# A change to a kernel

A Trainium2 kernel in Tile for eight cores. Each change is traced through the code before it is run; then its result is given, and at the end why.

## The inputs

From the reference program:

~~~python
kernel_name = 'mk_xattn_ffn_d1_seqx_r4_3042fd'
~~~

The reference program's inputs, by name, type and shape, before any split over the cores:

~~~text
x: bfloat16 [4, 512, 512]
ctx_2048: bfloat16 [4, 512, 512]
L0_ffn_Wr: bfloat16 [512, 8]
L0_ffn_Wg: bfloat16 [8, 512, 512]
L0_ffn_Wu: bfloat16 [8, 512, 512]
L0_ffn_Wd: bfloat16 [8, 512, 512]
~~~

## The kernel

This version passes the check below.

~~~python
from concourse import mybir, bass
from concourse.libnrt import (
    TRN2_NUM_CORES_PER_NODE,
    PhysicalAddress,
    get_dma_mask_from_physical,
    logical_to_physical_core_id,
)
from concourse.masks import make_identity
F = mybir.dt.float32
B = mybir.dt.bfloat16
U32 = mybir.dt.uint32
I32 = mybir.dt.int32
A = mybir.AluOpType
AF = mybir.ActivationFunctionType
X = mybir.AxisListType.X
C1 = 52
KC = 24576.0
def core_rank(phys, node):
    return [logical_to_physical_core_id(c, node, trn_type="TRN2") for c in range(TRN2_NUM_CORES_PER_NODE)].index(phys)
def route(phys, node, rank):
    me = core_rank(phys, node)
    dst = logical_to_physical_core_id(me - me % 8 + rank, node, trn_type="TRN2")
    return PhysicalAddress.from_phys(dst), get_dma_mask_from_physical(phys, dst)
def arms_needed():
    n = TRN2_NUM_CORES_PER_NODE
    maps = [[logical_to_physical_core_id(c, node, trn_type="TRN2") for c in range(n)] for node in range(4)]
    if all(m == maps[0] for m in maps):
        return n
    return 2 * n if maps[0] == maps[2] and maps[1] == maps[3] else 4 * n
def input_shard_spec():
    return {
        "x": (("core_a", "core_b"), "hbm", None),
        "ctx_2048": (("core_a", "core_b"), "hbm", None),
    }
def kernel(tc, ins, outs):
    nc = tc.nc
    out = outs[0]
    groups = [list(range(8))]
    with tc.sbuf_pool(name="sb", bufs=1) as sb, tc.psum_pool(name="ps", bufs=2) as pp:
        every = sb.tile([128, 2, 8, 2, 256], B, name="every")
        cx = [sb.tile([128, 2, n], B, name="cx%d" % n) for n in (512, 528)]
        ident = sb.tile([128, 128], B, name="ident")
        make_identity(nc, ident[:])
        nc.vector.memset(every[:, 0, 1:8].rearrange("p b c d -> p (b c d)").bitcast(F), 0.0)
        nc.gpsimd.memset(every[:, 1, 1:8].rearrange("p b c d -> p (b c d)").bitcast(F), 0.0)
        with tc.collective(replica_groups=groups, shared_outs=[every[:], cx[0][:], cx[1][:]], sems=10) as cc:
            with tc.manual_schedule():
                program(tc, ins, out, sb, pp, cc, every, cx, ident)
def program(tc, ins, out, sb, pp, cc, every, cx, ident):
        nc = tc.nc
        V, S, G, T = nc.vector, nc.scalar, nc.gpsimd, nc.tensor
        POOL = mybir.EngineType.Pool
        def psum(tag, shape, dt=F):
            return pp.tile(shape, dt, name="p" + tag, tag=tag)
        def warm(n, tag="mm"):
            p = psum(tag, [128, 512])
            for i in range(n):
                T.matmul(p[:], zf[:, 0:128], zf[:], start=True, stop=True)
        xb = sb.tile([128, 2, 512], B, name="xb")
        cb = sb.tile([128, 2, 512], B, name="cb")
        wr = sb.tile([128, 4, 9], B, name="wr")
        wg = sb.tile([128, 8, 4, 512], B, name="wg")
        wu = sb.tile([128, 8, 4, 512], B, name="wu")
        wd = sb.tile([128, 8, 4, 512], B, name="wd")
        for n in range(2):
            nc.sync.dma_start(out=cb[:, n], in_=ins["ctx_2048"][0, n * 128:n * 128 + 128])
        nc.sync.dma_start(out=xb[:], in_=ins["x"][0].rearrange("(a p) d -> p a d", p=128))
        nc.sync.dma_start(out=wr[:, :, 0:8], in_=ins["L0_ffn_Wr"][:].rearrange("(k p) e -> p k e", p=128))
        def load_gu(e):
            a = nc.sync.dma_start(out=wg[:, e], in_=ins["L0_ffn_Wg"][e].rearrange("(k p) f -> p k f", p=128))
            nc.sync.dma_start(out=wu[:, e], in_=ins["L0_ffn_Wu"][e].rearrange("(k p) f -> p k f", p=128))
            return a
        load_gu(0)
        load_gu(1)
        S.preload_act_table(AF.Sqrt)
        eps = sb.tile([128, 1], F, name="eps")
        V.memset(eps[:], 1e-5)
        zf = sb.tile([128, 512], B, name="zf")
        V.memset(zf[:], 0.0)
        sc9 = sb.tile([128, 2, 9], F, name="sc9")
        V.memset(sc9[:], 1.0)
        ones = sb.tile([128, 128], B, name="ones")
        G.memset(ones[:], 1.0)
        G.memset(wr[:, :, 8:9], 1.0)
        um = sb.tile([128, 128], B, name="um")
        G.affine_select(um[:], ones[:], [[1, 128]], A.is_gt, 0.0, base=0, channel_multiplier=-1)
        G.affine_select(um[:], um[:], [[1, 128]], A.not_equal, -128.0, base=0, channel_multiplier=-1)
        iop = sb.tile([128, 64], F, name="iop")
        G.iota(iop[:], [[1, 64]], base=-128, channel_multiplier=0, allow_small_or_imprecise_dtypes=True)
        G.memset(iop[:, C1:64], 4096.0)
        io8 = sb.tile([128, 8], F, name="io8")
        G.iota(io8[:], [[1, 8]], base=0, channel_multiplier=0, allow_small_or_imprecise_dtypes=True)
        sid = sb.tile([128, 1], F, name="sid")
        for h in range(2):
            G.iota(sid[64 * h:64 * h + 64], [[0, 1]], base=-128, channel_multiplier=1, allow_small_or_imprecise_dtypes=True)
            G.affine_select(sid[64 * h:64 * h + 64], sid[64 * h:64 * h + 64], [[0, 1]], A.is_ge, 4096.0,
                            base=C1 - 1, channel_multiplier=-1)
        hT = sb.tile([128, 8, 4, 2, 64], B, name="hT")
        warm(3)
        cam = sb.tile([128, 8], B, name="cam")
        st = sb.tile([128, 2, 6], F, name="st")
        mv = sb.tile([128, 2, 2], F, name="mv")
        nm1 = sb.tile([128, 2], F, name="nm1")
        sd1 = sb.tile([128, 2], F, name="sd1")
        rs1 = sb.tile([128, 2], F, name="rs1")
        xc = sb.tile([128, 2, 512], F, name="xc")
        cmx = sb.tile([8, 1], F, name="cmx")
        cdg = sb.tile([8, 8], B, name="cdg")
        csafe = sb.tile([128, 8], F, name="csafe")
        cs1 = sb.tile([128, 8], F, name="cs1")
        own = sb.tile([128, 1040], B, name="own")
        cdq0 = own[:, 1024:1040].bitcast(F)
        csum = sb.tile([128, 8], F, name="csum")
        xT = sb.tile([128, 4, 2, 128], B, name="xT")
        cmT = psum("g", [8, 128], B)
        cbp = psum("g", [128, 8])
        csp = psum("u", [128, 8])
        pxT = psum("u", [128, 4, 2, 128], B)
        for n in range(2):
            V.tensor_reduce(cam[:, 4 * n:4 * n + 4], cb[:, n].rearrange("p (k c) -> p k c", k=4), X, A.max,
                            apply_absolute_value=True)
        T.transpose(cmT[:], cam[:], ident[:])
        for k in range(4):
            for i in range(2):
                T.transpose(pxT[:, k, i], xb[:, i, k * 128:k * 128 + 128], ident[:])
        S.copy(xT[:, 0:2], pxT[:, 0:2])
        V.bn_stats(st[:, 0], xb[:, 0])
        V.tensor_reduce(cmx[:], cmT[:], X, A.max)
        V.bn_aggr(mv[:, 0], st[:, 0])
        V.tensor_scalar(cdg[:], ident[0:8, 0:8], cmx[:], None, A.mult)
        T.matmul(cbp[:], ones[0:8, :], cdg[:], start=True, stop=True)
        V.tensor_scalar(nm1[:, 0:1], mv[:, 0, 0:1], -1.0, None, A.mult)
        G.tensor_scalar(xc[:, 0], xb[:, 0], nm1[:, 0:1], 1.0, A.add, A.mult)
        V.bn_stats(st[:, 1], xb[:, 1])
        V.tensor_scalar(csafe[:], cbp[:], 1e-6, None, A.max)
        V.bn_aggr(mv[:, 1], st[:, 1])
        V.reciprocal(cs1[:], csafe[:])
        V.tensor_scalar(nm1[:, 1:2], mv[:, 1, 0:1], -1.0, None, A.mult)
        G.tensor_scalar(xc[:, 1], xb[:, 1], nm1[:, 1:2], 1.0, A.add, A.mult)
        V.tensor_scalar(cs1[:], cs1[:], 448.0, None, A.mult)
        S.activation(sd1[:], mv[:, :, 1], AF.Sqrt, bias=eps[:], scale=1.0)
        V.tensor_scalar(cdq0, csafe[:], 1.0 / 448.0, None, A.mult)
        V.reciprocal(rs1[:], sd1[:])
        for k in range(4):
            T.matmul(csp[:], ones[:], wr[:, k, 0:8], start=(k == 0), stop=(k == 3))
        warm(12)
        cq = sb.tile([128, 2, 2, 2, 128], F, name="cq")
        ct = sb.tile([128, 2, 512], B, name="ct")
        cd = sb.tile([128, 2, 512], B, name="cd")
        xq = sb.tile([128, 2, 4, 128], F, name="xq")
        xt = sb.tile([128, 2, 512], B, name="xt")
        xd = sb.tile([128, 2, 512], B, name="xd")
        xr = sb.tile([128, 2, 4, 128], B, name="xr")
        xv = sb.tile([128, 2, 4, 128], B, name="xv")
        xam = sb.tile([128, 2, 4], F, name="xam")
        xsafe = sb.tile([128, 2, 4], F, name="xsafe")
        xs1 = sb.tile([128, 2, 4], F, name="xs1")
        co = [own[:, 512 * h:512 * h + 512] for h in range(2)]
        cqf = [cq[:, h].rearrange("p a b c -> p (a b c)") for h in range(2)]
        xqf = [xq[:, h].rearrange("p b c -> p (b c)") for h in range(2)]
        xrf = [xr[:, h].rearrange("p b c -> p (b c)") for h in range(2)]
        rsb = rs1[:].unsqueeze(2).broadcast_to([128, 2, 4])
        def scale_act(o, i, s):
            S.activation(o, i, AF.Copy, scale=s)
        def scale_pool(o, i, s):
            G.tensor_scalar(o, i, s, 1.0, A.mult, A.mult)
        def times17(t, q):
            G.tensor_scalar(t, q, 17.0, 1.0, A.mult, A.mult)
        def absmax(i):
            V.tensor_reduce(xam[:, i], xc[:, i].rearrange("p (k c) -> p k c", k=4), X, A.max, apply_absolute_value=True)
        def rest(d, q, t):
            V.tensor_tensor(d, q, t, A.subtract)
        def join(r, t, d):
            V.tensor_tensor(r, t, d, A.add)
        def floor_ulp(r):
            return V.tensor_scalar(r, r, KC, KC, A.add, A.subtract)
        def cquant(h):
            for n in range(2):
                for kk in range(2):
                    k = 2 * h + kk
                    scale_act(cq[:, h, n, kk], cb[:, n, k * 128:k * 128 + 128], cs1[:, n * 4 + k:n * 4 + k + 1])
        cquant(1)
        times17(ct[:, 1], cqf[1])
        cquant(0)
        times17(ct[:, 0], cqf[0])
        absmax(0)
        absmax(1)
        V.tensor_tensor(xsafe[:], xam[:], rsb, A.mult)
        V.tensor_copy(csum[:], csp[:])
        V.tensor_scalar(xsafe[:], xsafe[:], 1e-4, None, A.max)
        rest(cd[:, 1], cqf[1], ct[:, 1])
        V.reciprocal(xs1[:], xsafe[:])
        join(co[1], ct[:, 1], cd[:, 1])
        V.scalar_tensor_tensor(xs1[:], xs1[:], 448.0, rsb, A.mult, A.mult)
        floor_ulp(co[1])
        rest(cd[:, 0], cqf[0], ct[:, 0])
        V.tensor_scalar(sc9[:, :, 0:8].rearrange("p a (k h) -> p a k h", h=2),
                        xsafe[:].unsqueeze(3).broadcast_to([128, 2, 4, 2]), 1.0 / 448.0, None, A.mult)
        join(co[0], ct[:, 0], cd[:, 0])
        last_round = floor_ulp(co[0])
        for i in range(2):
            for k in range(4):
                scale_act(xq[:, i, k], xc[:, i, k * 128:k * 128 + 128], xs1[:, i, k:k + 1])
        V.tensor_scalar(xt[:, 0], xqf[0], 17.0, None, A.mult)
        S.activation(xt[:, 1], xqf[1], AF.Copy, scale=17.0)
        S.copy(xT[:, 2:4], pxT[:, 2:4])
        parts = ((1, slice(512, 1040)), (0, slice(0, 512)))
        for arm in tc.SwitchCoreId([POOL], n=arms_needed()):
            phys = int(arm) % TRN2_NUM_CORES_PER_NODE
            rank = arm.logical % 8
            for n, part in parts:
                for to in (rank ^ 1, rank):
                    pa, mask = route(phys, arm.node_id_4, to)
                    cc.remote_dma(cx[n][:, rank % 2], own[:, part], remote_sem=cc.sems[8 + n], pid=pa.pnc,
                                  routing_id=pa.rid, dma_engine_mask=mask)
        for n, part in parts:
            cc.wait_inc(cc.sems[8 + n], 32, acquire=[cx[n][:]])
        gate = load_gu(2)
        tc.add_manual_dep(gate.ins, last_round.ins.name,
                          mybir.DependencyInfo(mybir.DependencyClass.Sync, mybir.DependencyReason.DATA),
                          reason="the swap goes first")
        for e in range(3, 8):
            load_gu(e)
        for j in range(2):
            for e in range(8):
                nc.sync.dma_start(
                    out=wd[:, e, :, j * 256:(j + 1) * 256],
                    in_=ins["L0_ffn_Wd"][e, :, j * 256:(j + 1) * 256].rearrange("(k p) f -> p k f", p=128))
        cdqk = sb.tile([128, 4, 4], F, name="cdqk")
        mw = sb.tile([128, 4, 4, 9], F, name="mw")
        ms = sb.tile([128, 4, 9], F, name="ms")
        mhl = sb.tile([128, 4, 2, 9], B, name="mhl")
        wqT = sb.tile([128, 4, 4, 128], B, name="wqT")
        xrT = sb.tile([128, 4, 2, 128], B, name="xrT")
        xvT = sb.tile([128, 4, 2, 128], B, name="xvT")
        mp = psum("g", [128, 4, 4, 9])
        KS = (2, 3, 0, 1)
        def cblk(k, n):
            at = (n % 2) * 256 + (k % 2) * 128
            return cx[k // 2][:, n // 2, at:at + 128]
        cps = {}
        def cturn(k, tag):
            cps[k] = psum(tag, [128, 4, 128], B)
            for n in range(4):
                T.transpose(cps[k][:, n], cblk(k, n), ident[:])
        def cevac(k, eng):
            if eng is V:
                V.tensor_tensor(wqT[:, k], cps[k][:], cdqk[:, k].unsqueeze(2).broadcast_to([128, 4, 128]), A.mult)
            else:
                for n in range(4):
                    scale_act(wqT[:, k, n], cps[k][:, n], cdqk[:, k, n:n + 1])
        def turn(dst, src, i, tag, eng):
            p = psum(tag, [128, 4, 128], B)
            for k in range(4):
                T.transpose(p[:, k], src[:, i, k], ident[:])
            if eng is V:
                V.tensor_copy(dst[:, :, i], p[:])
            else:
                S.copy(dst[:, :, i], p[:])
        def project(k):
            for n in range(4):
                T.matmul(mp[:, k, n], cblk(k, n), wr[:, n], start=True, stop=True)
        warm(3)
        project(2)
        project(3)
        cturn(2, "tp")
        cturn(3, "tp")
        warm(1)
        project(0)
        project(1)
        warm(4)
        rest(xd[:, 0], xqf[0], xt[:, 0])
        for a in range(2):
            V.tensor_copy(cdqk[:, :, 2 * a:2 * a + 2],
                          cx[1][:, a, 512:528].bitcast(F).rearrange("p (n k) -> p k n", k=4))
        join(xrf[0], xt[:, 0], xd[:, 0])
        rest(xd[:, 1], xqf[1], xt[:, 1])
        floor_ulp(xrf[0])
        join(xrf[1], xt[:, 1], xd[:, 1])
        V.tensor_tensor(mw[:], mp[:], cdqk[:].unsqueeze(3).broadcast_to([128, 4, 4, 9]), A.mult)
        floor_ulp(xrf[1])
        V.tensor_reduce(ms[:], mw[:].rearrange("p k n e -> p k e n"), X, A.add)
        for i in range(2):
            for k in range(4):
                scale_pool(xv[:, i, k], xr[:, i, k], sc9[:, i, 2 * k:2 * k + 1])
        cevac(2, S)
        turn(xrT, xr, 0, "u", S)
        cevac(3, S)
        V.tensor_copy(mhl[:, :, 0], ms[:])
        rp = psum("g", [128, 2, 9, 9])
        for i in range(2):
            for k in range(4):
                T.matmul(rp[:, i, 8], xT[:, k, i], wr[:, k], start=(k == 0), stop=(k == 3))
        warm(1)
        turn(xrT, xr, 1, "u", V)
        V.tensor_tensor(mhl[:, :, 1], ms[:], mhl[:, :, 0], A.subtract)
        turn(xvT, xv, 0, "u", S)
        cturn(0, "tp")
        for i in range(2):
            for k in range(4):
                T.matmul(rp[:, i, 2 * k:2 * k + 2], xrT[:, k, i], mhl[:, k], start=True, stop=True)
        cevac(0, S)
        cturn(1, "tp")
        turn(xvT, xv, 1, "u", S)
        aps = [psum("mm", [128, 512]) for i in range(2)]
        def attn(i):
            T.matmul(aps[i][:], ident[:], xb[:, i], start=True, stop=False)
            for n, k in enumerate(KS):
                T.matmul(aps[i][:], xvT[:, k, i], wqT[:, k].rearrange("p a b -> p (a b)"), start=False, stop=(n == 3))
        zs = sb.tile([128, 2, 9, 9], F, name="zs")
        V.tensor_tensor(zs[:], rp[:], sc9[:].unsqueeze(3).broadcast_to([128, 2, 9, 9]), A.mult)
        raw = sb.tile([128, 2, 9], F, name="raw")
        V.tensor_reduce(raw[:], zs[:].rearrange("p a g e -> p a e g"), X, A.add)
        cevac(1, V)
        nmean = sb.tile([128, 2], F, name="nmean")
        V.tensor_scalar(nmean[:], raw[:, :, 8], -1.0 / 512, None, A.mult)
        z = sb.tile([128, 2, 8], F, name="z")
        top = sb.tile([128, 2, 8], F, name="top")
        idx = sb.tile([128, 2, 8], U32, name="idx")
        for i in range(2):
            V.scalar_tensor_tensor(z[:, i], csum[:], nmean[:, i:i + 1], raw[:, i, 0:8], A.mult, A.add)
        for i in range(2):
            V.max(top[:, i], z[:, i])
        for i in range(2):
            V.max_index(idx[:, i], top[:, i], z[:, i])
        idf = sb.tile([128, 2, 2], F, name="idf")
        V.tensor_copy(idf[:], idx[:, :, 0:2])
        m12 = sb.tile([128, 2, 2, 8], F, name="m12")
        for j in range(2):
            V.tensor_tensor(m12[:, j], io8[:].unsqueeze(1).broadcast_to([128, 2, 8]),
                            idf[:, :, j].unsqueeze(2).broadcast_to([128, 2, 8]), A.is_equal)
        mk = sb.tile([128, 2, 8], B, name="mk")
        V.tensor_tensor(mk[:], m12[:, 0], m12[:, 1], A.add)
        pos = psum("g", [128, 2, 8])
        most = sb.tile([128, 1], I32, name="most")
        load = psum("u", [128, 2, 8])
        attn(0)
        attn(1)
        T.matmul(pos[:], um[:], mk[:], start=True, stop=True)
        T.matmul(load[:], ones[:], mk[:], start=True, stop=True)
        warm(9, "tp")
        x2 = sb.tile([128, 2, 512], F, name="x2")
        x2n = sb.tile([128, 2, 512], B, name="x2n")
        st2 = sb.tile([128, 2, 6], F, name="st2")
        mv2 = sb.tile([128, 2, 2], F, name="mv2")
        sd2 = sb.tile([128, 2], F, name="sd2")
        rs2 = sb.tile([128, 2], F, name="rs2")
        nm2 = sb.tile([128, 2], F, name="nm2")
        pm = sb.tile([128, 2, 8, C1], B, name="pm")
        pt = sb.tile([128, 2, 4, 128], B, name="pt")
        for i in range(2):
            S.copy(x2[:, i], aps[i][:])
        V.bn_stats(st2[:, 0], aps[0][:])
        V.tensor_tensor(pm[:, 0], iop[:, 0:C1].unsqueeze(1).broadcast_to([128, 8, C1]),
                        pos[:, 0].unsqueeze(2).broadcast_to([128, 8, C1]), A.is_equal)
        V.tensor_reduce(most[:], load[:].rearrange("p a e -> p (a e)"), X, A.max)
        V.bn_stats(st2[:, 1], aps[1][:])
        for i in range(2):
            V.bn_aggr(mv2[:, i], st2[:, i])
        S.activation(sd2[:], mv2[:, :, 1], AF.Sqrt, bias=eps[:], scale=1.0)
        V.tensor_tensor(pm[:, 1], iop[:, 0:C1].unsqueeze(1).broadcast_to([128, 8, C1]),
                        pos[:, 1].unsqueeze(2).broadcast_to([128, 8, C1]), A.is_equal)
        V.reciprocal(rs2[:], sd2[:])
        V.scalar_tensor_tensor(nm2[:], mv2[:, :, 0], -1.0, rs2[:], A.mult, A.mult)
        for i in range(2):
            V.tensor_scalar(x2n[:, i], x2[:, i], rs2[:, i:i + 1], nm2[:, i:i + 1], A.mult, A.add)
        S.preload_act_table(AF.Silu)
        wsl = sb.tile([128, 8], F, name="wsl")
        G.memset(wsl[:], 0.0)
        G.memset(hT[:, :, :, :, C1:64], 0.0)
        mrs = []
        for i in range(2):
            mr = sb.tile([128, 4, 2, 64], B, name="mr%d" % i)
            mk3 = mk[:, i].rearrange("p (a b) -> p a b", b=2)
            for h in range(2):
                G.tensor_copy(mr[:, :, h], mk3[:, :, h if i == 0 else 1 - h].unsqueeze(2).broadcast_to([128, 4, 64]))
            mrs.append(mr)
        xg = sb.tile([128, 4, 4, 4, C1], B, name="xg")
        gp = {}
        def gather(a):
            for i in range(2):
                for k in range(4):
                    if k % 2 == 0:
                        gp[i, k // 2] = psum(("tp", "mm")[i], [128, 2, 4, C1])
                    T.matmul(gp[i, k // 2][:, k % 2], x2n[:, i, k * 128:k * 128 + 128], pm[:, i, 4 * a:4 * a + 4],
                             start=True, stop=True)
                for k in range(4):
                    at = (slice(0, 4, 3), slice(1, 3))[i]
                    (S.copy if (k // 2 + i) % 2 == 0 else V.tensor_copy)(
                        xg[:, k, 2 * a:2 * a + 2, at],
                        gp[i, k // 2][:, k % 2].rearrange("p (a b) c -> p a b c", b=2))
        gap = sb.tile([128, 2], F, name="gap")
        th = sb.tile([128, 2], F, name="th")
        w12 = sb.tile([128, 2, 2], F, name="w12")
        wm = sb.tile([128, 2, 2, 8], F, name="wm")
        wts = sb.tile([128, 2, 8], B, name="wts")
        def route_weights():
            V.tensor_tensor(gap[:], top[:, :, 0], top[:, :, 1], A.subtract)
            V.scalar_tensor_tensor(gap[:], gap[:], 0.5, rs2[:], A.mult, A.mult)
            S.activation(th[:], gap[:], AF.Tanh)
            V.tensor_scalar(w12[:, 0], th[:], 0.5, 0.5, A.mult, A.add)
            V.tensor_scalar(w12[:, 1], th[:], -0.5, 0.5, A.mult, A.add)
            V.tensor_tensor(wm[:], m12[:], w12[:].unsqueeze(3).broadcast_to([128, 2, 2, 8]), A.mult)
            V.tensor_tensor(wts[:], wm[:, 0], wm[:, 1], A.add)
        def slot_weights():
            wsp = psum("mm", [128, 8])
            for e in range(8):
                for h in range(2):
                    i = h if e % 2 == 0 else 1 - h
                    T.matmul(wsp[64 * h:64 * h + C1, e:e + 1], pm[:, i, e], wts[:, i, e:e + 1], start=True, stop=True)
            for h in range(2):
                V.tensor_copy(wsl[64 * h:64 * h + C1], wsp[64 * h:64 * h + C1])
        def return_map(i):
            ptp = psum("mm", [128, 4, 128])
            for q in range(4):
                T.matmul(ptp[:, q], mrs[i][:, q].rearrange("p a b -> p (a b)"), um[:], start=True, stop=True)
            V.tensor_scalar(pt[:, i], ptp[:], sid[:], None, A.is_equal)
        yp = sb.tile([128, 2, 4, 2, 256], B, name="yp")
        def gate_up(e):
            pr, par = e // 2, e % 2
            pg = psum("g", [128, 4, 2 * C1])
            pu = psum("u", [128, 4, 2 * C1])
            for w, p in ((wg, pg), (wu, pu)):
                for f in range(4):
                    for k in range(4):
                        T.matmul(p[:, f], w[:, e, k, f * 128:f * 128 + 128],
                                 xg[:, k, pr, 2 * par:2 * par + 2].rearrange("p a b -> p (a b)"),
                                 start=(k == 0), stop=(k == 3))
            sg = sb.tile([128, 4, 2 * C1], B, name="sg", bufs=2)
            S.activation(sg[:], pg[:], AF.Silu)
            V.tensor_tensor(hT[:, e, :, :, 0:C1], pu[:].rearrange("p f (a b) -> p f a b", a=2),
                            sg[:].rearrange("p f (a b) -> p f a b", a=2), A.mult)
        def down(j, e):
            pr, par = e // 2, e % 2
            py = psum(("g", "u", "tp")[e % 3], [128, 256])
            for f in range(4):
                T.matmul(py[:], hT[:, e, f].rearrange("p a b -> p (a b)"), wd[:, e, f, j * 256:j * 256 + 256],
                         start=(f == 0), stop=(f == 3))
            for p, at in ((slice(0, 64), par), (slice(64, 128), 1 - par)):
                if e % 2:
                    V.tensor_scalar(yp[p, j, pr, at], py[p], wsl[p, e:e + 1], None, A.mult)
                else:
                    S.activation(yp[p, j, pr, at], py[p], AF.Copy, scale=wsl[p, e:e + 1])
        def combine(j, dst):
            po = [psum("mm", [128, 256]) for i in range(2)]
            for qs in ((0, 1, 2), (3,)):
                for i in range(2):
                    for q in qs:
                        T.matmul(po[i][:], pt[:, i, q], yp[:, j, q, i], start=(q == 0), stop=(q == 3))
            for i in range(2):
                V.tensor_tensor(dst(j, i), po[i][:], x2[:, i, j * 256:j * 256 + 256], A.add)
        REST = 128 - C1
        deepest = nc.values_load(most[0:1, 0:1], min_val=0, max_val=128)
        def spill():
            iox = sb.tile([128, REST], F, name="iox")
            G.iota(iox[:], [[1, REST]], base=C1 - 128, channel_multiplier=0, allow_small_or_imprecise_dtypes=True)
            sp = sb.tile([128, 16], F, name="spos")
            px = sb.tile([128, REST], B, name="px")
            pxt = sb.tile([128, 128], B, name="pxt")
            xe = sb.tile([128, 4, REST], B, name="xe")
            he = sb.tile([128, 4, REST], B, name="he")
            se = sb.tile([128, 4, REST], B, name="se")
            ye = sb.tile([128, 512], B, name="ye")
            we = sb.tile([128, 1], F, name="we")
            at = psum("g", [128, 16])
            T.matmul(at[:], um[:], mk[:].rearrange("p a e -> p (a e)"), start=True, stop=True)
            V.tensor_copy(sp[:], at[:])
            route_weights()
            with tc.For_i(0, 2, 1) as i:
                with tc.For_i(0, 8, 1) as e:
                    V.tensor_scalar(px[:], iox[:], sp[:, bass.ds(i * 8 + e, 1)], None, A.is_equal)
                    tg = psum("tp", [128, 4, REST])
                    for k in range(4):
                        T.matmul(tg[:, k], x2n[:, bass.ds(i, 1), k * 128:k * 128 + 128].rearrange("p a c -> p (a c)"),
                                 px[:], start=True, stop=True)
                    V.tensor_copy(xe[:], tg[:])
                    tp = psum("mm", [128, 128], B)
                    T.transpose(tp[0:REST], px[:], ident[:])
                    V.tensor_copy(pxt[0:REST], tp[0:REST])
                    tw = psum("mm", [128, 1])
                    T.matmul(tw[0:REST], px[:], wts[:, bass.ds(i, 1), bass.ds(e, 1)].rearrange("p a e -> p (a e)"),
                             start=True, stop=True)
                    V.tensor_copy(we[0:REST], tw[0:REST])
                    pg = psum("g", [128, 4, REST])
                    pu = psum("u", [128, 4, REST])
                    for w, p in ((wg, pg), (wu, pu)):
                        for f in range(4):
                            for k in range(4):
                                T.matmul(p[:, f], w[:, bass.ds(e, 1), k, f * 128:f * 128 + 128].rearrange(
                                    "p a c -> p (a c)"), xe[:, k], start=(k == 0), stop=(k == 3))
                    S.activation(se[:], pg[:], AF.Silu)
                    V.tensor_tensor(he[:], pu[:], se[:], A.mult)
                    ty = psum("tp", [128, 512])
                    for f in range(4):
                        T.matmul(ty[0:REST], he[:, f], wd[:, bass.ds(e, 1), f].rearrange("p a c -> p (a c)"),
                                 start=(f == 0), stop=(f == 3))
                    S.activation(ye[0:REST], ty[0:REST], AF.Copy, scale=we[0:REST])
                    to = psum("mm", [128, 512])
                    T.matmul(to[:], pxt[0:REST], ye[0:REST], start=True, stop=True)
                    mine = x2[:, bass.ds(i, 1)].rearrange("p a c -> p (a c)")
                    V.tensor_tensor(mine, to[:], mine, A.add)
        gather(0)
        with tc.If(deepest > C1):
            spill()
        for e in range(8):
            gate_up(e)
            if e == 0:
                gather(1)
            elif e == 2:
                route_weights()
            elif e == 4:
                slot_weights()
            elif e > 5:
                return_map(e - 6)
        of = out[:].flatten_outer_dims().rearrange("(r a p) d -> p r a d", r=8, p=128)
        pieces = [(slice(64 * h, 64 * h + 64), a) for a in range(2) for h in range(2)]
        def collect(j):
            for arm in tc.SwitchCoreId([POOL], n=arms_needed()):
                phys = int(arm) % TRN2_NUM_CORES_PER_NODE
                rank = arm.logical % 8
                if rank:
                    pa, mask = route(phys, arm.node_id_4, 0)
                    for n, (h, a) in enumerate(pieces):
                        cc.remote_dma(every[h, j, rank, a], every[h, j, 0, a], remote_sem=cc.sems[4 * j + n], pid=pa.pnc,
                                      routing_id=pa.rid, dma_engine_mask=mask)
                else:
                    cc.wait_entry_barrier(synchronizes=[every[:, j]])
                    n = 0
                    for r in range(1, 8):
                        src = logical_to_physical_core_id(arm.logical + r, arm.node_id_4, trn_type="TRN2")
                        n += bin(get_dma_mask_from_physical(src, phys)).count("1")
                    for m, (h, a) in enumerate(pieces):
                        cc.wait_inc(cc.sems[4 * j + m], n, acquire=[every[h, j, 1:8, a]])
            cols = slice(j * 256, j * 256 + 256)
            nc.sync.dma_start(out=of[:, 0, :, cols], in_=every[:, j, 0])
            for h, a in pieces:
                nc.sync.dma_start(out=of[h, 1:8, a, cols], in_=every[h, j, 1:8, a])
        for e in range(8):
            down(0, e)
        down(1, 0)
        combine(0, lambda j, i: every[:, j, 0, i])
        collect(0)
        for e in range(1, 8):
            down(1, e)
        combine(1, lambda j, i: every[:, j, 0, i])
        collect(1)
~~~

## The check

Each version is built for the chip and then run in the instruction-level simulator with its race detector on. The run must end, and the outputs must be finite and agree with the reference within bounds. A version can fail by a data race, a semaphore race, a deadlock, NaN or inf, wrong values, a read of memory that it has not written, or a refusal by the build. The simulator fills memory that was never written with NaN and refuses most reads of bytes that still belong to an earlier tile. Tile gives a tile its slot at its first write; tiles of one tag take their slots in the order in which the code first writes them, while other ready work may be reordered; a deadlock over slots is found when the kernel is built. The race detector takes semaphore waits and drains, with what follows from them, as order. Queue order serves between TensorE's matmuls and transposes, except in the row-tile case below; on another engine it does not order a compute instruction's write after an earlier compute instruction's read, whatever the distance. It also counts as data races, when nothing orders them, two engines on one PSUM bank and 32-partition quadrant, reads included; two matmuls from different row tiles of one tiling mode into one bank and quadrant; and two Pool instructions in which different Q7 cores both read or both write the same 16 partitions, the cores being counted from each operand's start partition. A wait on an engine's compute instruction covers its earlier compute instructions. Most reads of SBUF or PSUM bytes last written under another tensor's name are refused, padding included.

## Change 1, to the kernel above

~~~diff
--- before.py
+++ after.py
@@ -72,9 +72,7 @@
             return a
         load_gu(0)
         load_gu(1)
-        S.preload_act_table(AF.Sqrt)
-        eps = sb.tile([128, 1], F, name="eps")
-        V.memset(eps[:], 1e-5)
+        S.preload_act_table(AF.Silu)
         zf = sb.tile([128, 512], B, name="zf")
         V.memset(zf[:], 0.0)
         sc9 = sb.tile([128, 2, 9], F, name="sc9")
@@ -97,11 +95,15 @@
                             base=C1 - 1, channel_multiplier=-1)
         hT = sb.tile([128, 8, 4, 2, 64], B, name="hT")
         warm(3)
+        mhalf = sb.tile([128, 2], F, name="mhalf")
+        G.memset(mhalf[:], -0.5)
+        def rsqrt(o, var):
+            G.tensor_scalar(o, var, 1e-5, 1.0, A.add, A.mult)
+            G.tensor_tensor(o, o, mhalf[:, 0:o.shape[1]], A.pow)
         cam = sb.tile([128, 8], B, name="cam")
         st = sb.tile([128, 2, 6], F, name="st")
         mv = sb.tile([128, 2, 2], F, name="mv")
         nm1 = sb.tile([128, 2], F, name="nm1")
-        sd1 = sb.tile([128, 2], F, name="sd1")
         rs1 = sb.tile([128, 2], F, name="rs1")
         xc = sb.tile([128, 2, 512], F, name="xc")
         cmx = sb.tile([8, 1], F, name="cmx")
@@ -138,9 +140,8 @@
         V.tensor_scalar(nm1[:, 1:2], mv[:, 1, 0:1], -1.0, None, A.mult)
         G.tensor_scalar(xc[:, 1], xb[:, 1], nm1[:, 1:2], 1.0, A.add, A.mult)
         V.tensor_scalar(cs1[:], cs1[:], 448.0, None, A.mult)
-        S.activation(sd1[:], mv[:, :, 1], AF.Sqrt, bias=eps[:], scale=1.0)
         V.tensor_scalar(cdq0, csafe[:], 1.0 / 448.0, None, A.mult)
-        V.reciprocal(rs1[:], sd1[:])
+        rsqrt(rs1[:], mv[:, :, 1])
         for k in range(4):
             T.matmul(csp[:], ones[:], wr[:, k, 0:8], start=(k == 0), stop=(k == 3))
         warm(12)
@@ -179,10 +180,14 @@
                 for kk in range(2):
                     k = 2 * h + kk
                     scale_act(cq[:, h, n, kk], cb[:, n, k * 128:k * 128 + 128], cs1[:, n * 4 + k:n * 4 + k + 1])
+        def rest_pool(d, q, t):
+            G.tensor_tensor(d, q, t, A.subtract)
         cquant(1)
         times17(ct[:, 1], cqf[1])
         cquant(0)
         times17(ct[:, 0], cqf[0])
+        rest_pool(cd[:, 0], cqf[0], ct[:, 0])
+        S.copy(xT[:, 2:4], pxT[:, 2:4])
         absmax(0)
         absmax(1)
         V.tensor_tensor(xsafe[:], xam[:], rsb, A.mult)
@@ -193,7 +198,6 @@
         join(co[1], ct[:, 1], cd[:, 1])
         V.scalar_tensor_tensor(xs1[:], xs1[:], 448.0, rsb, A.mult, A.mult)
         floor_ulp(co[1])
-        rest(cd[:, 0], cqf[0], ct[:, 0])
         V.tensor_scalar(sc9[:, :, 0:8].rearrange("p a (k h) -> p a k h", h=2),
                         xsafe[:].unsqueeze(3).broadcast_to([128, 2, 4, 2]), 1.0 / 448.0, None, A.mult)
         join(co[0], ct[:, 0], cd[:, 0])
@@ -201,9 +205,8 @@
         for i in range(2):
             for k in range(4):
                 scale_act(xq[:, i, k], xc[:, i, k * 128:k * 128 + 128], xs1[:, i, k:k + 1])
-        V.tensor_scalar(xt[:, 0], xqf[0], 17.0, None, A.mult)
-        S.activation(xt[:, 1], xqf[1], AF.Copy, scale=17.0)
-        S.copy(xT[:, 2:4], pxT[:, 2:4])
+        for i in range(2):
+            V.tensor_scalar(xt[:, i], xqf[i], 17.0, None, A.mult)
         parts = ((1, slice(512, 1040)), (0, slice(0, 512)))
         for arm in tc.SwitchCoreId([POOL], n=arms_needed()):
             phys = int(arm) % TRN2_NUM_CORES_PER_NODE
@@ -260,58 +263,62 @@
         def project(k):
             for n in range(4):
                 T.matmul(mp[:, k, n], cblk(k, n), wr[:, n], start=True, stop=True)
-        warm(3)
+        aps = [psum("mm", [128, 512]) for i in range(2)]
+        def attn(i, ks):
+            for k in ks:
+                T.matmul(aps[i][:], xvT[:, k, i], wqT[:, k].rearrange("p a b -> p (a b)"), start=False,
+                         stop=(k == KS[3]))
+        warm(3, "u")
         project(2)
         project(3)
         cturn(2, "tp")
         cturn(3, "tp")
-        warm(1)
+        warm(1, "u")
         project(0)
         project(1)
-        warm(4)
+        rest_pool(xd[:, 1], xqf[1], xt[:, 1])
         rest(xd[:, 0], xqf[0], xt[:, 0])
         for a in range(2):
             V.tensor_copy(cdqk[:, :, 2 * a:2 * a + 2],
                           cx[1][:, a, 512:528].bitcast(F).rearrange("p (n k) -> p k n", k=4))
         join(xrf[0], xt[:, 0], xd[:, 0])
-        rest(xd[:, 1], xqf[1], xt[:, 1])
         floor_ulp(xrf[0])
         join(xrf[1], xt[:, 1], xd[:, 1])
         V.tensor_tensor(mw[:], mp[:], cdqk[:].unsqueeze(3).broadcast_to([128, 4, 4, 9]), A.mult)
         floor_ulp(xrf[1])
         V.tensor_reduce(ms[:], mw[:].rearrange("p k n e -> p k e n"), X, A.add)
         for i in range(2):
-            for k in range(4):
+            for k in range(4 - 2 * i):
                 scale_pool(xv[:, i, k], xr[:, i, k], sc9[:, i, 2 * k:2 * k + 1])
         cevac(2, S)
-        turn(xrT, xr, 0, "u", S)
         cevac(3, S)
-        V.tensor_copy(mhl[:, :, 0], ms[:])
+        for i in range(2):
+            T.matmul(aps[i][:], ident[:], xb[:, i], start=True, stop=False)
         rp = psum("g", [128, 2, 9, 9])
         for i in range(2):
             for k in range(4):
                 T.matmul(rp[:, i, 8], xT[:, k, i], wr[:, k], start=(k == 0), stop=(k == 3))
-        warm(1)
+        turn(xrT, xr, 0, "u", S)
+        V.tensor_copy(mhl[:, :, 0], ms[:])
+        cturn(0, "tp")
+        for k in (2, 3):
+            V.tensor_scalar(xv[:, 1, k], xr[:, 1, k], sc9[:, 1, 2 * k:2 * k + 1], None, A.mult)
+        V.tensor_tensor(mhl[:, :, 1], ms[:], mhl[:, :, 0], A.subtract)
         turn(xrT, xr, 1, "u", V)
-        V.tensor_tensor(mhl[:, :, 1], ms[:], mhl[:, :, 0], A.subtract)
+        cturn(1, "tp")
+        cevac(0, S)
         turn(xvT, xv, 0, "u", S)
-        cturn(0, "tp")
         for i in range(2):
             for k in range(4):
                 T.matmul(rp[:, i, 2 * k:2 * k + 2], xrT[:, k, i], mhl[:, k], start=True, stop=True)
-        cevac(0, S)
-        cturn(1, "tp")
+        cevac(1, V)
         turn(xvT, xv, 1, "u", S)
-        aps = [psum("mm", [128, 512]) for i in range(2)]
-        def attn(i):
-            T.matmul(aps[i][:], ident[:], xb[:, i], start=True, stop=False)
-            for n, k in enumerate(KS):
-                T.matmul(aps[i][:], xvT[:, k, i], wqT[:, k].rearrange("p a b -> p (a b)"), start=False, stop=(n == 3))
+        attn(0, KS)
+        attn(1, KS)
         zs = sb.tile([128, 2, 9, 9], F, name="zs")
         V.tensor_tensor(zs[:], rp[:], sc9[:].unsqueeze(3).broadcast_to([128, 2, 9, 9]), A.mult)
         raw = sb.tile([128, 2, 9], F, name="raw")
         V.tensor_reduce(raw[:], zs[:].rearrange("p a g e -> p a e g"), X, A.add)
-        cevac(1, V)
         nmean = sb.tile([128, 2], F, name="nmean")
         V.tensor_scalar(nmean[:], raw[:, :, 8], -1.0 / 512, None, A.mult)
         z = sb.tile([128, 2, 8], F, name="z")
@@ -331,40 +338,41 @@
                             idf[:, :, j].unsqueeze(2).broadcast_to([128, 2, 8]), A.is_equal)
         mk = sb.tile([128, 2, 8], B, name="mk")
         V.tensor_tensor(mk[:], m12[:, 0], m12[:, 1], A.add)
+        most = sb.tile([128, 1], I32, name="most")
         pos = psum("g", [128, 2, 8])
-        most = sb.tile([128, 1], I32, name="most")
         load = psum("u", [128, 2, 8])
-        attn(0)
-        attn(1)
         T.matmul(pos[:], um[:], mk[:], start=True, stop=True)
         T.matmul(load[:], ones[:], mk[:], start=True, stop=True)
-        warm(9, "tp")
+        warm(7, "tp")
         x2 = sb.tile([128, 2, 512], F, name="x2")
         x2n = sb.tile([128, 2, 512], B, name="x2n")
         st2 = sb.tile([128, 2, 6], F, name="st2")
         mv2 = sb.tile([128, 2, 2], F, name="mv2")
-        sd2 = sb.tile([128, 2], F, name="sd2")
         rs2 = sb.tile([128, 2], F, name="rs2")
         nm2 = sb.tile([128, 2], F, name="nm2")
+        poss = sb.tile([128, 2, 8], F, name="poss")
+        def place(pr, at):
+            V.tensor_tensor(pm[:, :, 2 * pr:2 * pr + 2], iop[:, 0:C1].unsqueeze(1).unsqueeze(1).broadcast_to([128, 2, 2, C1]),
+                            at[:, :, 2 * pr:2 * pr + 2].unsqueeze(3).broadcast_to([128, 2, 2, C1]), A.is_equal)
         pm = sb.tile([128, 2, 8, C1], B, name="pm")
         pt = sb.tile([128, 2, 4, 128], B, name="pt")
-        for i in range(2):
-            S.copy(x2[:, i], aps[i][:])
-        V.bn_stats(st2[:, 0], aps[0][:])
-        V.tensor_tensor(pm[:, 0], iop[:, 0:C1].unsqueeze(1).broadcast_to([128, 8, C1]),
-                        pos[:, 0].unsqueeze(2).broadcast_to([128, 8, C1]), A.is_equal)
+        def stats(i):
+            V.bn_stats(st2[:, i], aps[i][:])
+            V.bn_aggr(mv2[:, i], st2[:, i])
+            rsqrt(rs2[:, i:i + 1], mv2[:, i, 1:2])
+            V.scalar_tensor_tensor(nm2[:, i:i + 1], mv2[:, i, 0:1], -1.0, rs2[:, i:i + 1], A.mult, A.mult)
+        def norm_act(i, c):
+            S.activation(x2n[:, i, c], x2[:, i, c], AF.Identity, bias=nm2[:, i:i + 1], scale=rs2[:, i:i + 1])
+        S.copy(x2[:, 0], aps[0][:])
+        stats(0)
+        norm_act(0, slice(0, 512))
+        place(0, pos)
+        stats(1)
+        S.copy(x2[:, 1], aps[1][:])
+        V.tensor_scalar(x2n[:, 1, 0:256], x2[:, 1, 0:256], rs2[:, 1:2], nm2[:, 1:2], A.mult, A.add)
+        norm_act(1, slice(256, 512))
+        V.tensor_copy(poss[:], pos[:])
         V.tensor_reduce(most[:], load[:].rearrange("p a e -> p (a e)"), X, A.max)
-        V.bn_stats(st2[:, 1], aps[1][:])
-        for i in range(2):
-            V.bn_aggr(mv2[:, i], st2[:, i])
-        S.activation(sd2[:], mv2[:, :, 1], AF.Sqrt, bias=eps[:], scale=1.0)
-        V.tensor_tensor(pm[:, 1], iop[:, 0:C1].unsqueeze(1).broadcast_to([128, 8, C1]),
-                        pos[:, 1].unsqueeze(2).broadcast_to([128, 8, C1]), A.is_equal)
-        V.reciprocal(rs2[:], sd2[:])
-        V.scalar_tensor_tensor(nm2[:], mv2[:, :, 0], -1.0, rs2[:], A.mult, A.mult)
-        for i in range(2):
-            V.tensor_scalar(x2n[:, i], x2[:, i], rs2[:, i:i + 1], nm2[:, i:i + 1], A.mult, A.add)
-        S.preload_act_table(AF.Silu)
         wsl = sb.tile([128, 8], F, name="wsl")
         G.memset(wsl[:], 0.0)
         G.memset(hT[:, :, :, :, C1:64], 0.0)
@@ -376,19 +384,14 @@
                 G.tensor_copy(mr[:, :, h], mk3[:, :, h if i == 0 else 1 - h].unsqueeze(2).broadcast_to([128, 4, 64]))
             mrs.append(mr)
         xg = sb.tile([128, 4, 4, 4, C1], B, name="xg")
-        gp = {}
-        def gather(a):
+        def gather(pr):
+            gp = [psum(("tp", "mm")[i], [128, 4, 2, C1]) for i in range(2)]
             for i in range(2):
                 for k in range(4):
-                    if k % 2 == 0:
-                        gp[i, k // 2] = psum(("tp", "mm")[i], [128, 2, 4, C1])
-                    T.matmul(gp[i, k // 2][:, k % 2], x2n[:, i, k * 128:k * 128 + 128], pm[:, i, 4 * a:4 * a + 4],
+                    T.matmul(gp[i][:, k], x2n[:, i, k * 128:k * 128 + 128], pm[:, i, 2 * pr:2 * pr + 2],
                              start=True, stop=True)
-                for k in range(4):
-                    at = (slice(0, 4, 3), slice(1, 3))[i]
-                    (S.copy if (k // 2 + i) % 2 == 0 else V.tensor_copy)(
-                        xg[:, k, 2 * a:2 * a + 2, at],
-                        gp[i, k // 2][:, k % 2].rearrange("p (a b) c -> p a b c", b=2))
+            S.copy(xg[:, :, pr, 0:4:3], gp[0][:])
+            V.tensor_copy(xg[:, :, pr, 1:3], gp[1][:])
         gap = sb.tile([128, 2], F, name="gap")
         th = sb.tile([128, 2], F, name="th")
         w12 = sb.tile([128, 2, 2], F, name="w12")
@@ -441,14 +444,35 @@
                     V.tensor_scalar(yp[p, j, pr, at], py[p], wsl[p, e:e + 1], None, A.mult)
                 else:
                     S.activation(yp[p, j, pr, at], py[p], AF.Copy, scale=wsl[p, e:e + 1])
-        def combine(j, dst):
+        yl = sb.tile([128, 2, 256], B, name="yl")
+        def down_last(par):
+            e = 6 + par
+            for c, eng in ((0, V), (1, S)):
+                cols = slice(c * 128, c * 128 + 128)
+                py = psum(("g", "u")[c], [128, 128])
+                for f in range(4):
+                    T.matmul(py[:], hT[:, e, f].rearrange("p a b -> p (a b)"),
+                             wd[:, e, f, 256 + c * 128:256 + c * 128 + 128], start=(f == 0), stop=(f == 3))
+                if c:
+                    S.activation(yl[:, par, cols], py[:], AF.Copy, scale=wsl[:, e:e + 1])
+                else:
+                    V.tensor_scalar(yl[:, par, cols], py[:], wsl[:, e:e + 1], None, A.mult)
+        def combine(j):
             po = [psum("mm", [128, 256]) for i in range(2)]
-            for qs in ((0, 1, 2), (3,)):
+            steps = [[(pt[:, i, q], yp[:, j, q, i]) for q in range(3 + (j == 0))] for i in range(2)]
+            if j:
                 for i in range(2):
-                    for q in qs:
-                        T.matmul(po[i][:], pt[:, i, q], yp[:, j, q, i], start=(q == 0), stop=(q == 3))
+                    for par in range(2):
+                        h = i if par == 0 else 1 - i
+                        rows = slice(64 * h, 64 * h + 64)
+                        steps[i].append((pt[rows, i, 3], yl[rows, par]))
+            n = len(steps[0])
+            for at in (range(n - 1), (n - 1,)):
+                for i in range(2):
+                    for m in at:
+                        T.matmul(po[i][:], steps[i][m][0], steps[i][m][1], start=(m == 0), stop=(m == n - 1))
             for i in range(2):
-                V.tensor_tensor(dst(j, i), po[i][:], x2[:, i, j * 256:j * 256 + 256], A.add)
+                V.tensor_tensor(every[:, j, 0, i], po[i][:], x2[:, i, j * 256:j * 256 + 256], A.add)
         REST = 128 - C1
         deepest = nc.values_load(most[0:1, 0:1], min_val=0, max_val=128)
         def spill():
@@ -502,13 +526,15 @@
         gather(0)
         with tc.If(deepest > C1):
             spill()
+        for pr in range(1, 4):
+            place(pr, poss)
         for e in range(8):
             gate_up(e)
-            if e == 0:
-                gather(1)
-            elif e == 2:
+            if e in (0, 2, 4):
+                gather(e // 2 + 1)
+            elif e == 1:
                 route_weights()
-            elif e == 4:
+            elif e == 5:
                 slot_weights()
             elif e > 5:
                 return_map(e - 6)
@@ -538,9 +564,11 @@
         for e in range(8):
             down(0, e)
         down(1, 0)
-        combine(0, lambda j, i: every[:, j, 0, i])
+        combine(0)
         collect(0)
-        for e in range(1, 8):
+        for e in range(1, 6):
             down(1, e)
-        combine(1, lambda j, i: every[:, j, 0, i])
+        for par in range(2):
+            down_last(par)
+        combine(1)
         collect(1)
~~~

### Trace

1. The diff, hunk by hunk.
 - Table preload becomes Silu; `eps`, `sd1`, `sd2` go.
 - `mhalf` [128,2] and `rsqrt` (two Pool instructions) are added; `rs1` and `rs2` now come from Pool.
 - `rest_pool` moves `cd[:, 0]` and `xd[:, 1]` to Pool; `S.copy(xT[:, 2:4], ...)` moves up; both `xt` halves go to VectorE.
 - `aps` (tag "mm") opens early with the identity matmul; some warms move to tag "u"; the turns and evacuations are reordered; `xv[:, 1, 2:4]` goes to VectorE.
 - `stats`, `norm_act`, `place` and `poss` replace the old normalisation.
 - `gather` runs per pair, one PSUM tile per i.
 - `down_last` and `yl` [128,2,256] replace `down(1, 6)` and `down(1, 7)`; `combine` gets 64-row matmuls for j=1.
 - `place(1..3)` follows the spill; the gate_up side jobs are re-timed; the last loop becomes `range(1, 6)`.

2. `rsqrt`: does anything read `eps`, `sd1` or `sd2` still? Both Sqrt activations are removed with them. `rsqrt(rs1[:], mv[:, :, 1])` uses `mhalf[:, 0:2]`; `rsqrt(rs2[:, i:i + 1], ...)` uses `mhalf[:, 0:1]`. `G.memset(mhalf[:], -0.5)` writes all of it earlier. Operands are SBUF fp32, so Pool's lack of PSUM access does not matter. The second instruction works in place on the same partitions, which the same Q7 cores own. Variance plus 1e-5 is positive, so the power stays finite.

3. Pool subtractions: `rest_pool(cd[:, 0], cqf[0], ct[:, 0])` follows `times17(ct[:, 0], ...)`, and `join(co[0], ...)` reads `cd[:, 0]` later. `rest_pool(xd[:, 1], xqf[1], xt[:, 1])` comes after the VectorE write of `xt[:, 1]` and before `join(xrf[1], ...)`. Each tile has a writer before its reader; Tile supplies the cross-engine waits.

4. Tag "mm", two slots. Could `aps` deadlock? Earlier "mm" tiles are the first warms, which have no later reader. `aps[0]` and `aps[1]` are first written by `T.matmul(aps[i][:], ident[:], xb[:, i], start=True, stop=False)`. The next "mm" user is `gather(0)`, `gp[1]`, which needs `aps[0]` released by `S.copy(x2[:, 0], ...)` and `bn_stats`. No "mm" tile is written between, as the warms there use "u" and "tp". The queues do not circle. The two accumulation groups sit in different banks, so one `first_mm` does not clear the other.

5. Tag "tp": `cturn(2)`, `cturn(3)`, `cturn(0)`, `cturn(1)`. The third needs `cevac(2, S)`, the fourth `cevac(3, S)`; both come first on ScalarE and depend only on `cdqk` from VectorE. Tag "u": turn xrT 0, xrT 1, xvT 0, xvT 1, `load`; the third waits for the ScalarE copy of the first, and the fourth for the VectorE copy of the second. `cevac(1, V)` needs `cturn(1)`, which precedes it on TensorE. Tag "g": `mp` is freed by `mw`, `rp` by `zs`, `pos` by the `poss` copy. No cycle appears.

6. Does `xv` get fully written? Pool loop `range(4 - 2 * i)`: i=0 writes k 0..3, i=1 writes k 0..1; the VectorE loop writes k 2 and 3 for i=1. `turn(xvT, xv, 1, ...)` comes after all. `attn(i, KS)` ends with `stop` at k == 1, the last of (2, 3, 0, 1). This closes.

7. `place`: pr=0 reads `pos` and writes `pm[:, :, 0:2]` before `gather(0)`; `poss` is copied before the spill allocates tag "g", and pr 1..3 read it. Pairs 1, 2, 3 are gathered after e = 0, 2, 4, before gate_up of e = 2, 4, 6. `slot_weights` after e=5 finds `pm` full and `wts` set after e=1. `gp` holds 4·2·52 = 416 fp32, 1664 bytes, inside a bank. The `xg` slots 0:4:3 and 1:3 match the old mapping.

8. `down_last`: is `yl` completely written and correctly mapped? For par=0, e=6, `py` covers 128 partitions, with columns 0..127 to VectorE and 128..255 to ScalarE. `wsl` is memset then filled, and the `hT` padding is zeroed. In the old code even e put half 0 at i=0 and half 1 at i=1; `h = i if par == 0 else 1 - i` says the same, and flips for e=7. `yp[:, 1, 3]` is no longer written, and `range(3 + (j == 0))` no longer reads it for j=1. Values are right.

9. `combine(1)`, run by hand. `n` = 5. Steps 0..2 take all 128 rows. For i=0, step 3 has rows 0..63 (par 0, h=0) and step 4 has rows 64..127. For i=1, step 3 has rows 64..127 and step 4 has rows 0..63.
 The issue order is po[0] steps 0,1,2,3; po[1] steps 0,1,2,3; po[0] step 4; po[1] step 4.
 Operands are legal: the start partitions 0 and 64 match on both sides, K=64.

10. Question: what orders po[1] step 3 and po[1] step 4? The outputs are the same `po[i][:]`, 128 partitions by 256 columns: one bank, all four quadrants. Step 3 reads partitions 64..127 and step 4 partitions 0..63, so they are two row tiles of the same 64-row tiling mode. The only instruction between is po[0] step 4, also in row tile 64, so not even a full-array matmul separates them. The Trainium skill's PSUM page says different row tiles may not access one bank at the same time and that software must synchronise them; it measured a collision, or silently wrong sums, for such pairs.

11. Does some wait close it? Step 4 of i=1 needs `yl` for par=1, produced by VectorE and ScalarE from `py` tiles whose matmuls precede every combine matmul on TensorE. Such a wait covers earlier work only, not step 3. The first reader of `po[1]`, the final `V.tensor_tensor`, comes after step 4. Both writers are TensorE, where Tile gives queue order only, and that does not serve across row tiles of one tiling mode in one bank and quadrant. Nothing orders the pair.

12. po[0] steps 3 and 4 also lie in different row tiles; three full-array matmuls into the other bank stand between them, and whether that counts as order need not be settled. Elsewhere the 64-partition splits in `slot_weights` are on the output side, with K=128, so they are column tiles and do not share the fault.

13. Weighing: the reordering, slots and values traced close. The two row-tile writes into the bank of `po[1]` are unordered on every schedule and on every core, and the stated detector names that case. The forecast is a data race in `combine(1)`.

Verdict before the run: it fails with a data race (chance of passing: 5 in 100).

### Result

The version failed with a data race.

~~~text
concourse.bass_interp.WorkerRaceCondition: Worker process crashed during simulation: 1 (exit code 1), 2 (exit code 1), 3 (exit code 1), 4 (exit code 1), 5 (exit code 1), 6 (exit code 1), 7 (exit code 1), 8 (exit code 1)
Worker 1 raised bass_rust.PsumBankConflict: PSUM bank conflict (core 0): PE WRITE(pmm_3240) and the earlier PE WRITE(pmm_3240) both use PSUM bank 1, partitions 0-31, and nothing orders them: the earlier instruction is PE instruction #1024 and engine PE is only synchronized with PE instructions through #1016. PSUM collision: two Tensor Engine matmuls from different row tiles (stationary operands at SBUF partitions 0 and 64, tiling mode 64x128) write the same PSUM bank quadrant (partitions 0-127 and 0-127) without ordering. The PE array runs different row tiles of one tiling mode concurrently; o [cut]
Prior Instruction I-3245 :  PE Matmult wait:S[Activation_88]>=68 out=[dt.float32@pmm_3240_set:[[256, 128], [1, 256]]] in=[dt.bfloat16@yl_1541_set:[[512, 64], [1, 256]], dt.bfloat16@pt_1506_set+384:[[1024, 64], [1, 128]]] start_tensor_calc=False stop_tensor_calc=False tile_size=(64, 128) tile_position=(0, 0) ldweights=False  layer=timed_kernel
Current Instruction I-3250 :  PE Matmult wait:S[Activation_88]>=69 out=[dt.float32@pmm_3240_set:[[256, 128], [1, 256]]] in=[dt.bfloat16@yl_1541_set+33024:[[512, 64], [1, 256]], dt.bfloat16@pt_1506_set+65920:[[1024, 64], [1, 128]]] start_tensor_calc=False stop_tensor_calc=True tile_size=(64, 128) tile_position=(64, 0) ldweights=False  update:S[PE_88]++1 layer=timed_kernel
Prior Instruction Traceback:
File "kernel.py", line 48, in kernel
program(tc, ins, out, sb, pp, cc, every, cx, ident)
File "kernel.py", line 573, in program
combine(1)
File "kernel.py", line 473, in combine
T.matmul(po[i][:], steps[i][m][0], st
~~~

## Trying a fix

Steps 10 and 12 found it. `pmm_3240` is `po[0]`: `pt` +384 with `yl` +0 is its step 3, +65920 with +33024 its step 4, partitions 0 and 64. For the checker, intervening TensorE matmuls supply no order; #1024 lies past #1016. `po[1]` has the same slip; K=128 mends both.

~~~diff
--- before.py
+++ after.py
@@ -454,8 +454,9 @@
                     T.matmul(py[:], hT[:, e, f].rearrange("p a b -> p (a b)"),
                              wd[:, e, f, 256 + c * 128:256 + c * 128 + 128], start=(f == 0), stop=(f == 3))
-                if c:
-                    S.activation(yl[:, par, cols], py[:], AF.Copy, scale=wsl[:, e:e + 1])
-                else:
-                    V.tensor_scalar(yl[:, par, cols], py[:], wsl[:, e:e + 1], None, A.mult)
+                for p, at in ((slice(0, 64), par), (slice(64, 128), 1 - par)):
+                    if c:
+                        S.activation(yl[p, at, cols], py[p], AF.Copy, scale=wsl[p, e:e + 1])
+                    else:
+                        V.tensor_scalar(yl[p, at, cols], py[p], wsl[p, e:e + 1], None, A.mult)
         def combine(j):
             po = [psum("mm", [128, 256]) for i in range(2)]
@@ -463,8 +464,5 @@
             if j:
                 for i in range(2):
-                    for par in range(2):
-                        h = i if par == 0 else 1 - i
-                        rows = slice(64 * h, 64 * h + 64)
-                        steps[i].append((pt[rows, i, 3], yl[rows, par]))
+                    steps[i].append((pt[:, i, 3], yl[:, i]))
             n = len(steps[0])
             for at in (range(n - 1), (n - 1,)):
~~~

Each `yl[:, i]` now holds both halves meant for output i, so one K=128 matmul with `pt[:, i, 3]` replaces the two row tiles, and no 64-row pair is left in `combine`. Both experts together write all 128 rows and 256 columns of each i. No tile is added, and each `py` bank keeps one evacuating engine. What remains is a fault after this point, in the last collection or in the values, which the stopped run could not show. Chance of passing: 88 in 100.

The patched version passed the check.

The run confirms that K=128 matmuls on `yl[:, i]` clear the race and keep the values in bounds; the patched version was not run on a chip. The patch cures the fault. It gives up the 128-partition evacuation, two instructions per expert becoming four, and expert 6's separate K=64 term; the column split stays. "Steps 10 and 12 found it" overstates: step 12 left the `po[0]` pair open.

## Why change 1 failed

Queue order does not serve across row tiles of one tiling mode in one bank and quadrant; the check states it. Before the change, `down` placed each 64-row half in `yp` at evacuation, so every `combine` matmul contracted over 128 rows.

On a chip (not run), the Trainium skill's PSUM page reports a collision or silently wrong sums for such writes at the same time. This pair has four matmuls between its two writes, and the run does not show whether the two would overlap on a chip.

The trace in hindsight. Steps 9 and 10 decided it, by the row-tile rule, but named `po[1]` steps 3 and 4. The run stopped on the `po[0]` pair, which step 12 left open with "need not be settled". The result settles that doubt for the checker: matmuls between do not count as order. They were four, since `po[1]` step 3 on rows 64 to 127 follows the three full-array ones that step 12 counted. The `po[1]` pair has the same shape, but no run reports it; the patched version removes both pairs.

Step 5 is false in "depend only on `cdqk` from VectorE": `cevac` also reads `cps[k]`, written by TensorE's transposes; its conclusion stands. Step 11's "precede every combine matmul" holds for `combine(1)` only, since `combine(0)` is issued before `down_last`; its conclusion stands too.

To carry over. When matmuls from different row tiles of one tiling mode write one PSUM bank and quadrant, as 64-row halves that accumulate into one tile do, check for a wait that covers the earlier matmul, or an explicit drain, between them: the checker does not accept matmuls issued in between as order.
